# A change to a kernel

A Trainium2 kernel in raw Bass. Each change is traced through the code before it is run; then its result is given, and at the end why.

## The inputs

From the reference program:

~~~python
kernel_name = 'mk_seq_postln_d1_jaxref_r8_812c93'
~~~

The reference program's inputs, by name, type and shape:

~~~text
L0_attn_hidden_states: float32 [4, 256, 256]
L0_attn_W_in: float32 [10304, 256]
L0_attn_conv_w: float32 [6144, 4]
L0_attn_conv_b: float32 [6144]
L0_attn_dt_bias: float32 [64]
L0_attn_A_log: float32 [64]
L0_attn_D: float32 [64]
L0_attn_norm_weight: float32 [4096]
L0_attn_W_out: float32 [256, 4096]
L0_ffn_sim_matrix: float32 [256, 32]
L0_ffn_gates: float32 [32]
L0_ffn_w_q: float32 [32, 64, 256]
L0_ffn_w_k: float32 [32, 64, 256]
L0_ffn_w_v: float32 [32, 64, 256]
L0_ffn_o_weights: float32 [32, 64, 256]
~~~

## The kernel

This version passes the check below. Parts that the changes do not touch are left out, as marked.

~~~python
from contextlib import ExitStack
import concourse.bass as bass
from concourse import mybir
F32 = mybir.dt.float32
F32R = mybir.dt.float32r
BF16 = mybir.dt.bfloat16
ALU = mybir.AluOpType
ACT = mybir.ActivationFunctionType
AX_X = mybir.AxisListType.X
P = 128
BATCH, SEQ, DM = 4, 256, 256
TOK = BATCH * SEQ
NTT = TOK // P
KT = DM // P
HEADS, HD, NSTATE, GROUPS = 64, 64, 128, 8
HG = HEADS // GROUPS
PAIRS = HG // 2
GCH = HG * HD
XT = GCH // P
CONV_T = XT + 2
NT = CONV_T + XT
TAPS = 4
BLK = 3 * P
NPART = 3
HALF = TOK // 2
EPS = 1e-5
EXPERTS, EH = 32, 64
QUART = 4
EHQ = EH // QUART
TOPK = EXPERTS // 2
NEG = -3.4028234663852886e38
CONV_U = 2 * CONV_T
GATE_U = 2 * XT
UNITS = CONV_U + GATE_U
QS = BATCH * PAIRS
MISC = ([("x0", 0), ("x1", 0), ("s", 0), ("x0", 1), ("x1", 1), ("s", 1), ("q", 0), ("o", 0)]
        + [("x0", 2), ("x1", 2), ("s", 2), ("q", 1), ("o", 1)]
        + [("x0", 3), ("x1", 3), ("s", 3), ("q", 2), ("o", 2), ("q", 3), ("o", 3)])
MISCS = len(MISC)
MISC_AT = {use: i for i, use in enumerate(MISC)}
DT_STEPS, CS_STEPS, LN2 = 3, 29, 47
LN1, V_SEQ, V_NORM, V_EXP, V_ROUTE = 19, 28, 29, 46, 50
CONSTS = 15
def kernel_body(nc, xT, x_rows, w_in, w_dt, conv_wb, dt_bias, a_log, d_norm,
                          w_out, sim, gates, w_v, w_o, out):
    with ExitStack() as ctx:
        def sb(name, shape, dt=F32):
            return ctx.enter_context(nc.sbuf_tensor(name, shape, dt))
        def sem(name):
            return ctx.enter_context(nc.semaphore(name))
        cs_l_dram = nc.dram_tensor("cs_l_dram", (BATCH, NPART, HEADS, BLK), BF16, kind="Internal").ap()
        cs_s_dram = nc.dram_tensor("cs_s_dram", (BATCH, NPART, HEADS, SEQ), BF16, kind="Internal").ap()
# ... lines 53 to 57 left out
        conv = [sb(f"conv{k}", [P, CONV_T * TOK]) for k in range(2)]
        gate = sb("gate", [P, XT * TOK])
        xdt = [sb(f"xdt{k}", [P, 2, GCH]) for k in range(2)]
# ... lines 61 to 69 left out
        wo_nw = sb("wo_nw", [P, XT, DM])
        acc = sb("acc", [P, NTT, DM])
        res = sb("res", [P, NTT, DM])
        dt_tok = sb("dt_tok", [P, NTT, HEADS])
        ident = sb("ident", [P, P])
# ... lines 75 to 98 left out
        mean_w = sb("mean_w", [P, 1])
        def head_rows(t, k, w=TOK):
            return t[0:HEADS, k * TOK:k * TOK + w]
        sp_abs, dt_T, abar, cs1, rest = (head_rows(conv[1], k) for k in range(5))
# ... lines 103 to 112 left out
        NB = EHQ * QUART * BATCH
# ... lines 114 to 118 left out
        def bank(name):
            return ctx.enter_context(nc.psum_tensor(name, [P, 512], F32))
        proj = [bank("proj0"), bank("proj1")]
        lmat = ctx.enter_context(nc.psum_tensor("lmat", [P, 2, 512], F32))
# ... lines 123 to 130 left out
        cs_stored = sem("cs_stored")
# ... lines 132 to 144 left out
        proj_ready = sem("proj_ready")
        tap_done = sem("tap_done")
        conv_done = sem("conv_done")
        gate_done = sem("gate_done")
        silu_done = sem("silu_done")
        misc_ready = sem("misc_ready")
        misc_free = sem("misc_free")
# ... lines 152 to 157 left out
        gated = sem("gated")
# ... lines 159 to 162 left out
        wo_scaled = sem("wo_scaled")
# ... lines 164 to 171 left out
        def misc_no(g, kind, b):
            return g * MISCS + MISC_AT[(kind, b)]
        def misc_bank(kind, b):
            return misc[MISC_AT[(kind, b)] % 2]
        def conv_tile(k, j):
            return conv[k][:, j * TOK:(j + 1) * TOK]
        block = ctx.enter_context(nc.Block())
        @block.sync
        def _(sp):
# ... lines 181 to 200 left out
            def load_cs(g, b):
                h = slice(HG * g, HG * g + HG) if isinstance(g, int) else bass.ds(HG * g, HG)
                sp.dma_start(cs_l[b % 2][0:NPART, :, :], cs_l_dram[b, :, h, :]).then_inc(cs_loaded[b % 2], 16)
                sp.dma_start(cs_s[b % 2][NPART:2 * NPART, :, :], cs_s_dram[b, :, h, :]) \
                    .then_inc(cs_loaded[b % 2], 16)
            load_cs(0, 0)
            load_cs(0, 1)
            def step(g, k, weights, next_group):
                if weights:
                    sp.wait_ge(conv_done, CONV_U * (g + 1))
                    sp.dma_start(taps_of[k][:, :, :], conv_wb[g + 2]).then_inc(taps_loaded[k], 16)
                    sp.wait_ge(w_lo_done, 2 * g + 4)
                    sp.dma_start(w_raw[:, 0:NT * KT * P], w_in[g + 2]).then_inc(w_loaded, 16)
                if next_group:
                    sp.wait_ge(gated, 1 + BATCH * g)
                    sp.dma_start(dnw[1 - k][:, :, :], d_norm[g + 1]).then_inc(dnw_loaded[1 - k], 16)
                    sp.wait_ge(wo_scaled, g + 1)
                    sp.dma_start(wo_raw[:, :, :], w_out[g + 1]).then_inc(wo_loaded, 16)
                for b in range(BATCH):
                    if not next_group and b >= 2:
                        continue
                    sp.wait_ge(l_ready, QS * g + PAIRS * (b + 1))
                    if b < 2:
                        load_cs(g, b + 2)
                    else:
                        load_cs(g + 1, b - 2)
# ... lines 227 to 229 left out
            step(GROUPS - 2, 0, False, True)
            sp.wait_ge(gated, 1 + BATCH * (GROUPS - 1))
            for q in range(QUART):
                sp.dma_start(wv_sb[32 * q:32 * q + 32], w_v[:, EHQ * q:EHQ * (q + 1), :]).then_inc(experts_loaded, 16)
# ... lines 234 to 243 left out
        def _(pe):
            def unit(n, u):
                j, half = (u // 2, u % 2) if u < CONV_U else \
                    (CONV_T + (u - CONV_U) % XT, (u - CONV_U) // XT)
                if u == 0:
                    pe.wait_ge(w_lo_done, 2 * n + 1)
                if u == CONV_U:
                    pe.wait_ge(w_lo_done, 2 * n + 2)
                if u in (0, 1):
                    if not (isinstance(n, int) and n == 0):
                        pe.wait_ge(gate_done, GATE_U * n - 1 + u)
                elif u < CONV_U + 2:
                    pe.wait_ge(conv_done, CONV_U * n + u - 1)
                else:
                    pe.wait_ge(gate_done, GATE_U * n + u - CONV_U - 1)
                parts = [(w, x, k) for k in range(KT) for w, x in ((w_hi, x_hi), (w_hi, x_lo), (w_lo, x_hi))]
                for i, (w, x, k) in enumerate(parts):
                    mm = pe.matmul(proj[u % 2][:, :], lhsT=w[:, j, k, :],
                                   rhs=x[:, k, half * HALF:(half + 1) * HALF],
                                   start=(i == 0), stop=(i == len(parts) - 1))
                mm.then_inc(proj_ready, 1)
            def misc_wait(g, kind, b):
                pe.wait_ge(misc_free, misc_no(g, kind, b) + 1)
            def turn_and_score(g, k, b):
                if b == 0:
                    pe.wait_ge(silu_done, 3 * g + 3)
                for c in range(2):
                    misc_wait(g, f"x{c}", b)
                    for j in range(XT):
                        mm = pe.transpose(misc_bank(f"x{c}", b)[:, j * P:(j + 1) * P],
                                          conv_tile(k, j)[:, b * SEQ + c * P:b * SEQ + (c + 1) * P], ident[:, :])
                    mm.then_inc(misc_ready, 1)
                misc_wait(g, "s", b)
                bt, ct = conv_tile(k, XT), conv_tile(k, XT + 1)
                t0 = b * SEQ
                pe.matmul(misc_bank("s", b)[:, 0:SEQ], lhsT=bt[:, t0:t0 + P], rhs=ct[:, t0:t0 + SEQ],
                          start=True, stop=True)
                pe.matmul(misc_bank("s", b)[:, SEQ:BLK], lhsT=bt[:, t0 + P:t0 + SEQ],
                          rhs=ct[:, t0 + P:t0 + SEQ], start=True, stop=True).then_inc(misc_ready, 1)
            def differences(g, q):
                b, p = q // PAIRS, q % PAIRS
                if p == 0:
                    pe.wait_ge(cs_loaded[b % 2], 32 * (2 * g + b // 2 + 1))
                pe.wait_ge(mix_done, QS * g + q + 1)
                for i in range(2):
                    h = 2 * p + i
                    pe.matmul(lmat[:, i, 0:SEQ], lhsT=cs_s[b % 2][:, h, 0:P],
                              rhs=cs_l[b % 2][:, h, 0:SEQ], start=True, stop=True)
                    mm = pe.matmul(lmat[:, i, SEQ:BLK], lhsT=cs_s[b % 2][:, h, P:SEQ],
                                   rhs=cs_l[b % 2][:, h, SEQ:BLK], start=True, stop=True)
                mm.then_inc(l_ready, 1)
            def mixed(g, q):
                b, p = q // PAIRS, q % PAIRS
                pe.wait_ge(mix_done, QS * g + q + 2)
                pe.wait_ge(y_free, QS * g + q + 1)
                yp = yps[q % 2]
                for i in range(2):
                    ch = slice((2 * p + i) * HD, (2 * p + i + 1) * HD)
                    pe.matmul(yp[i * HD:(i + 1) * HD, P:SEQ], lhsT=xdt[b % 2][:, 1, ch],
                              rhs=mix[q % 2][:, i, SEQ:BLK], start=True, stop=False,
                              skip_group_check=True)
                for i in range(2):
                    ch = slice((2 * p + i) * HD, (2 * p + i + 1) * HD)
                    mm = pe.matmul(yp[i * HD:(i + 1) * HD, 0:SEQ], lhsT=xdt[b % 2][:, 0, ch],
                                   rhs=mix[q % 2][:, i, 0:SEQ], start=False, stop=True,
                                   skip_group_check=True)
                mm.then_inc(y_ready, 1)
            def project_out(g, b):
                misc_wait(g, "q", b)
                pe.wait_ge(sqsum_done, BATCH * g + b + 1)
                for t in range(2):
                    mm = pe.matmul(misc_bank("q", b)[:, t:t + 1], lhsT=sq_sum[:, t * P:(t + 1) * P],
                                   rhs=ones[:, 0:1], start=True, stop=True)
                mm.then_inc(misc_ready, 1)
                misc_wait(g, "o", b)
                if b == 0:
                    pe.wait_ge(wo_scaled, g + 1)
                for t in range(2):
                    for j in range(XT):
                        mm = pe.matmul(misc_bank("o", b)[:, t * DM:(t + 1) * DM],
                                       lhsT=y[b % 2][:, j, t * P:(t + 1) * P], rhs=wo_nw[:, j, :],
                                       start=(j == 0), stop=(j == XT - 1))
                mm.then_inc(misc_ready, 1)
            def step(g, k, project):
                turn_and_score(g, k, 0)
                for q in range(QS):
                    b, p = q // PAIRS, q % PAIRS
                    if p == 3 and b + 1 < BATCH:
                        turn_and_score(g, k, b + 1)
                    if p == 2 and b >= 1:
                        project_out(g, b - 1)
                    differences(g, q)
                    if q >= 1:
                        mixed(g, q - 1)
                    if project and q < CONV_U:
                        unit(g + 1, q)
                mixed(g, QS - 1)
                if project:
                    for u in range(CONV_U, CONV_U + XT):
                        unit(g + 1, u)
                project_out(g, BATCH - 1)
                if project:
                    for u in range(CONV_U + XT, UNITS):
                        unit(g + 1, u)
            pe.wait_ge(x_lo_done, 1)
            pe.wait_ge(small_loaded, 16 * 5)
            for half in range(2):
                for k in range(KT):
                    mm = pe.matmul(proj[half][0:HEADS, :], lhsT=wdt[:, k, :],
                                   rhs=x_raw[:, k, half * HALF:(half + 1) * HALF],
                                   start=(k == 0), stop=(k == KT - 1))
                mm.then_inc(dt_ps, 1)
            pe.wait_ge(consts, CONSTS)
            pe.wait_ge(v_step, DT_STEPS)
            for t in range(NTT):
                mm = pe.transpose(misc[0][:, t * HEADS:(t + 1) * HEADS], dt_T[:, t * P:(t + 1) * P],
                                  ident[0:HEADS, 0:HEADS])
            mm.then_inc(dt_ps, 1)
            for u in range(UNITS):
                unit(0, u)
            with pe.Fori(0, (GROUPS - 2) // 2) as i:
                step(2 * i, 0, True)
                step(2 * i + 1, 1, True)
            step(GROUPS - 2, 0, True)
            step(GROUPS - 1, 1, False)
            for t in range(NTT):
                pe.wait_ge(tail_v, LN1 + t)
# ... lines 371 to 375 left out
                if t % 2 == 1:
                    mm.then_inc(tail_pe, 1)
            for k in range(KT):
                for b in range(BATCH):
                    for t in range(2):
                        mm = pe.matmul(yps[0][:, k * BATCH + b:k * BATCH + b + 1],
                                       lhsT=acc[:, 2 * b + t, k * P:(k + 1) * P], rhs=mean_w[:, :],
                                       start=(t == 0), stop=(t == 1))
            mm.then_inc(tail_pe, 1)
            pe.wait_ge(tail_v, V_SEQ)
            for k in range(KT):
# ... lines 387 to 391 left out
            for k in range(KT):
                mm = pe.matmul(yps[1][0:BATCH, 64:65], lhsT=seqsq[:, k, :], rhs=ones[:, 0:1],
                               start=(k == 0), stop=(k == KT - 1))
            mm.then_inc(tail_pe, 1)
            pe.wait_ge(tail_v, V_ROUTE)
            for w in range(2):
                mm = pe.matmul(yps[0][:, 16 + w * BATCH:16 + (w + 1) * BATCH],
                               lhsT=small[:, 12 + 4 * w:16 + 4 * w, :], rhs=ident[0:BATCH, 0:BATCH],
                               start=True, stop=True)
            mm.then_inc(tail_pe, 1)
            pe.wait_ge(tail_v, V_ROUTE + 2)
            pe.wait_ge(experts_loaded, 16 * 2 * QUART)
            for w, src, dst in ((0, wv_sb, misc[0]), (1, wo_sb, misc[1])):
                for k in range(KT):
                    for h in range(EHQ):
                        c0 = (k * EHQ + h) * QUART * BATCH
                        mm = pe.matmul(dst[:, c0:c0 + QUART * BATCH], lhsT=src[:, h, k * P:(k + 1) * P],
                                       rhs=route[:, w, :, :], start=True, stop=True)
                mm.then_inc(tail_pe, 1)
            for b in range(BATCH):
                if b == 0:
# ... lines 413 to 415 left out
                for k in range(KT):
                    mm = pe.matmul(proj[b % 2][0:EH, 0:SEQ], lhsT=wvT[:, k, :, b],
                                   rhs=x1T[:, k, b * SEQ:(b + 1) * SEQ], start=(k == 0), stop=(k == KT - 1))
                mm.then_inc(tail_pe, 1)
                if b == 1:
                    pe.wait_ge(tail_v, V_ROUTE + 3)
                    for bb in range(BATCH):
                        for k in range(KT):
                            mm = pe.transpose(lmat[0:EH, bb // 2, (bb % 2) * DM + k * P:(bb % 2) * DM + (k + 1) * P],
                                              woT[:, k, :, bb], ident[:, :])
                    mm.then_inc(wo_turned, 1)
            pe.wait_ge(tail_v, V_ROUTE + 4)
            for t in range(NTT):
# ... lines 429 to 435 left out
        def _(act):
            def split_hi(n, part):
                lo, hi = (0, CONV_T) if part == 0 else (CONV_T, NT)
                act.wait_ge(w_loaded, 16 * n + 16)
                if not (isinstance(n, int) and n == 0):
                    act.wait_ge(proj_ready, UNITS * n - (GATE_U if part == 0 else 0))
                act.activation(w_hi[:, lo:hi, :, :].rearrange("p t k c -> p (t k c)"),
                               w_raw[:, lo * KT * P:hi * KT * P], ACT.Copy).then_inc(w_hi_done, 1)
            def first_tap(n, k, u, loads):
                j, half = u // 2, u % 2
                if u == 0 and not (isinstance(n, int) and n < 1):
                    act.wait_ge(gated, 1 + BATCH * (n - 1))
                if u == 0:
                    act.wait_ge(taps_loaded[k], 16 * (loads + 1))
                act.wait_ge(proj_ready, UNITS * n + u + 1)
                act.activation(conv_tile(k, j)[:, half * HALF:(half + 1) * HALF], proj[u % 2][:, :], ACT.Identity,
                               bias=taps_of[k][:, j, TAPS:TAPS + 1],
                               scale=taps_of[k][:, j, TAPS - 1:TAPS]).then_inc(tap_done, 1)
            def silus(n, k):
                for i in range(3):
                    act.wait_ge(conv_done, CONV_U * n + 4 * (i + 1))
                    v = conv[k][:, 2 * i * TOK:2 * (i + 1) * TOK]
                    act.activation(v, v, ACT.Silu).then_inc(silu_done, 1)
            def gates_of(n, half):
                if not (isinstance(n, int) and n == 0):
                    act.wait_ge(gated, 1 + BATCH * (n - 1) + 2 * half + 2)
                elif half == 0:
                    act.wait_ge(cs_stored, 2 * 16 * BATCH)
                for j in range(XT):
                    u = half * XT + j
                    act.wait_ge(proj_ready, UNITS * n + CONV_U + u + 1)
                    act.activation(gate[:, j * TOK + half * HALF:j * TOK + (half + 1) * HALF],
                                   proj[u % 2][:, :], ACT.Silu).then_inc(gate_done, 1)
            def square(g, b):
                act.wait_ge(gated, 1 + BATCH * g + b + 1)
                act.activation(squares[:, :, :], y[b % 2][:, :, :], ACT.Square).then_inc(sq_done, 1)
            def step(turn, k, project, split):
                g = 2 * turn + k
                for q in range(QS):
                    b, p = q // PAIRS, q % PAIRS
                    act.wait_ge(l_ready, QS * g + q + 1)
                    diag = lmat[:, :, 0:BLK].rearrange("p i (c l) -> p i c l", c=3)[:, :, 0:3:2, :]
                    act.activation(diag, diag, ACT.Relu).then_inc(relu_done, 1)
                    act.wait_ge(relu_done, QS * g + q + 1)
                    act.activation(lmat[:, :, 0:BLK], lmat[:, :, 0:BLK], ACT.Exp, scale=-1.0).then_inc(exp_done, 1)
                    if p == 1 and b >= 1:
                        square(g, b - 1)
                    if project and q < CONV_U:
                        first_tap(g + 1, 1 - k, q, turn + k)
                if split:
                    split_hi(g + 2, 0)
                if project:
                    silus(g + 1, 1 - k)
                    gates_of(g + 1, 0)
                square(g, BATCH - 1)
                if project:
                    gates_of(g + 1, 1)
                if split:
                    split_hi(g + 2, 1)
            act.wait_ge(x_loaded, 16)
            act.activation(x_hi[:, :, :], x_raw, ACT.Copy).then_inc(x_hi_done, 1)
            split_hi(0, 0)
            split_hi(0, 1)
# ... lines 499 to 507 left out
            act.wait_ge(a_step, 4)
            act.activation(sp_abs, sp_abs, ACT.Ln, bias=1.0).then_inc(a_step, 1)
            act.activation(simsq[:, :, :], simw[:, :, :], ACT.Square).then_inc(a_step, 1)
            act.activation(sig[:, :], sig[:, :], ACT.Sigmoid).then_inc(a_step, 1)
            for u in range(CONV_U):
                first_tap(0, 0, u, 0)
            silus(0, 0)
            gates_of(0, 0)
            gates_of(0, 1)
            split_hi(1, 0)
            split_hi(1, 1)
            with act.Fori(0, (GROUPS - 2) // 2) as i:
                step(i, 0, True, True)
                step(i, 1, True, True)
            step(GROUPS // 2 - 1, 0, True, False)
            step(GROUPS // 2 - 1, 1, False, False)
            for b in range(BATCH):
                act.wait_ge(tail_pe, b + 1)
                act.activation(x1T[:, :, b * SEQ:(b + 1) * SEQ],
                               proj[b % 2][:, :].rearrange("p (k t) -> p k t", k=KT), ACT.Copy).then_inc(tail_a, 1)
            act.wait_ge(tail_v, V_EXP)
            act.activation(small[:, 9, :], small[:, 8, :], ACT.Exp).then_inc(a_step, 1)
# ... lines 530 to 532 left out
            for b in range(BATCH):
                act.wait_ge(tail_pe, 10 + b)
                act.activation(comb[:, b, :], proj[b % 2][0:EH, 0:SEQ], ACT.Copy).then_inc(tail_a, 1)
        @block.vector
        def _(dve):
            steps = [0]
            def chain(ins):
                steps[0] += 1
                ins.then_inc(v_step, 1)
                dve.wait_ge(v_step, steps[0])
            def taps(n, k, u):
                j, half = u // 2, u % 2
                dve.wait_ge(tap_done, CONV_U * n + u + 1)
                src = proj[u % 2][:, :].rearrange("p (b t) -> p b t", t=SEQ)
                dst = conv_tile(k, j)[:, half * HALF:(half + 1) * HALF].rearrange("p (b t) -> p b t", t=SEQ)
                for s in range(1, TAPS):
                    ins = dve.scalar_tensor_tensor(
                        out=dst[:, :, s:SEQ], in0=src[:, :, 0:SEQ - s], scalar=taps_of[k][:, j, TAPS - 1 - s:TAPS - s],
                        in1=dst[:, :, s:SEQ], op0=ALU.mult, op1=ALU.add)
                    if s < TAPS - 1:
                        ins.then_inc(tap_step, 1)
                        dve.wait_ge(tap_step, (TAPS - 2) * (CONV_U * n + u) + s)
                    else:
                        ins.then_inc(conv_done, 1)
            def take_x_and_score(g, b):
                for c in range(2):
                    dve.wait_ge(misc_ready, misc_no(g, f"x{c}", b) + 1)
                    src = misc_bank(f"x{c}", b)[:, :].rearrange("p (h c) -> p h c", h=HG)
                    h0 = bass.ds(HG * g, HG) if not isinstance(g, int) else slice(HG * g, HG * g + HG)
                    dts = dt_tok[:, 2 * b + c, h0].unsqueeze(2).to_broadcast([P, HG, HD])
                    dve.tensor_tensor(xdt[b % 2][:, c, :].rearrange("p (h c) -> p h c", h=HG), src, dts,
                                      ALU.mult).then_inc(misc_free, 1)
                dve.wait_ge(misc_ready, misc_no(g, "s", b) + 1)
                dve.tensor_tensor(score[b % 2][:, :], misc_bank("s", b)[:, 0:BLK], mask[:, :],
                                  ALU.mult).then_inc(misc_free, 1)
                dve.wait_ge(misc_free, misc_no(g, "s", b) + 3)
            def mixing(g, q):
                b = q // PAIRS
                dve.wait_ge(exp_done, QS * g + q + 1)
                dve.tensor_tensor(mix[q % 2][:, :, :], lmat[:, :, 0:BLK],
                                  score[b % 2][:, :].unsqueeze(1).to_broadcast([P, 2, BLK]),
                                  ALU.mult).then_inc(mix_done, 1)
            def take_y(g, k, q):
                b, p = q // PAIRS, q % PAIRS
                dve.wait_ge(y_ready, QS * g + q + 1)
                ins = dve.scalar_tensor_tensor(
                    out=y[b % 2][:, p, :], in0=conv_tile(k, p)[:, b * SEQ:(b + 1) * SEQ], scalar=dnw[k][:, 0, p:p + 1],
                    in1=yps[q % 2][:, 0:SEQ], op0=ALU.mult, op1=ALU.add)
                ins.then_inc(y_free, 1)
            def take_var(g, b):
                dve.wait_ge(misc_ready, misc_no(g, "q", b) + 1)
                dve.tensor_scalar(var[b % 2][:, :], misc_bank("q", b)[:, 0:2], 1.0 / GCH, EPS,
                                  ALU.mult, ALU.add).then_inc(misc_free, 1)
            def take_out(g, b):
                dve.wait_ge(misc_ready, misc_no(g, "o", b) + 1)
                dve.wait_ge(rstd_done, BATCH * g + b + 1)
                dve.wait_ge(acc_done, BATCH * g + b + 1)
                for t in range(2):
                    a = acc[:, 2 * b + t, :]
                    ins = dve.scalar_tensor_tensor(out=a, in0=misc_bank("o", b)[:, t * DM:(t + 1) * DM],
                                                   scalar=rstd[b % 2][:, t:t + 1], in1=a,
                                                   op0=ALU.mult, op1=ALU.add)
                    ins.then_inc(acc_done if t == 0 else misc_free, 1)
            def step(turn, k, project):
                g = 2 * turn + k
                dve.wait_ge(dnw_loaded[k], 16 * (turn + 1))
                take_x_and_score(g, 0)
                for q in range(QS):
                    b, p = q // PAIRS, q % PAIRS
                    if p == 3:
                        if b >= 1:
                            take_out(g, b - 1)
                        if b + 1 < BATCH:
                            take_x_and_score(g, b + 1)
                    if p == 2 and b >= 1:
                        take_var(g, b - 1)
                    mixing(g, q)
                    if q >= 1:
                        take_y(g, k, q - 1)
                    if project and q < CONV_U:
                        taps(g + 1, 1 - k, q)
                take_y(g, k, QS - 1)
                take_var(g, BATCH - 1)
                take_out(g, BATCH - 1)
            dve.memset(acc[:, :, :], 0.0).then_inc(acc_done, BATCH)
            dve.memset(mean_w[:, :], 1.0 / SEQ).then_inc(misc_free, 2)
            dve.memset(mhalf[:, :], -0.5).then_inc(mix_done, 1)
            dve.memset(top[:, :, :], 0.0).then_inc(y_free, 2)
            dve.wait_ge(a_step, 2)
            dve.wait_ge(small_loaded, 16 * 5)
            for half in range(2):
# ... lines 624 to 653 left out
            dve.wait_ge(dt_ps, 3)
            dve.tensor_copy(dt_tok[:, :, :].rearrange("p t h -> p (t h)"), misc[0][:, :]).then_inc(v_step, 1)
            steps[0] += 1
            dve.wait_ge(v_step, steps[0])
            for u in range(CONV_U):
                taps(0, 0, u)
            with dve.Fori(0, (GROUPS - 2) // 2) as i:
                step(i, 0, True)
                step(i, 1, True)
            step(GROUPS // 2 - 1, 0, True)
            step(GROUPS // 2 - 1, 1, False)
            tv = [0]
            def tail(ins, wait=True):
                tv[0] += 1
                ins.then_inc(tail_v, 1)
                if wait:
                    dve.wait_ge(tail_v, tv[0])
            dve.wait_ge(res_loaded, 16)
            dve.wait_ge(misc_free, GROUPS * MISCS + 2)
            tail(dve.tensor_tensor(acc[:, :, :], acc[:, :, :], res[:, :, :], ALU.add))
            for t in range(NTT):
# ... lines 675 to 680 left out
            for t in range(NTT):
                tail(dve.tensor_scalar(acc[:, t, :], acc[:, t, :], bna[:, t, 0:1], lnr[:, t:t + 1],
                                       ALU.subtract, ALU.mult), wait=False)
            dve.wait_ge(tail_pe, 5)
            tail(dve.tensor_copy(seqT[:, :, :].rearrange("p k b -> p (k b)"), yps[0][:, 0:KT * BATCH]))
# ... lines 686 to 739 left out
            dve.wait_ge(v_step, steps[0])
            dve.tensor_scalar(lnv[:, :], bna[:, :, 1], EPS, None, ALU.add).then_inc(v_step, 1)
            steps[0] += 1
            assert steps[0] == LN2, steps[0]
            dve.wait_ge(tail_p, 3)
            for t in range(NTT):
                dve.tensor_scalar(x2[:, t, :], x2[:, t, :], bna[:, t, 0:1], lnr[:, t:t + 1],
                                  ALU.subtract, ALU.mult).then_inc(normed, 1)
        @block.gpsimd
        def _(pool):
            def split_lo(n, part):
                lo, hi = (0, CONV_T) if part == 0 else (CONV_T, NT)
                pool.wait_ge(w_hi_done, 2 * n + 1 + part)
                pool.tensor_tensor(w_lo[:, lo:hi, :, :].rearrange("p t k c -> p (t k c)"),
                                   w_raw[:, lo * KT * P:hi * KT * P],
                                   w_hi[:, lo:hi, :, :].rearrange("p t k c -> p (t k c)").bitcast(F32),
                                   ALU.subtract).then_inc(w_lo_done, 1)
            def scale_out_weights(g, k, loads):
                pool.wait_ge(dnw_loaded[k], 16 * (loads + 1))
                pool.wait_ge(wo_loaded, 16 * g + 16)
                pool.tensor_tensor(wo_nw[:, :, :], wo_raw[:, :, :],
                                   dnw[k][:, 1, :].unsqueeze(2).to_broadcast([P, XT, DM]),
                                   ALU.mult).then_inc(wo_scaled, 1)
            def gate_y(g, b):
                pool.wait_ge(y_free, QS * g + PAIRS * (b + 1) + 2)
                if b % 2 == 0:
                    pool.wait_ge(gate_done, GATE_U * g + XT * (b // 2 + 1))
                gv = gate[:, :].rearrange("p (j t) -> p j t", j=XT)[:, :, b * SEQ:(b + 1) * SEQ]
                pool.tensor_tensor(y[b % 2][:, :, :], y[b % 2][:, :, :], gv, ALU.mult).then_inc(gated, 1)
                pool.wait_ge(sq_done, BATCH * g + b + 1)
                pool.tensor_tensor(sq_half[:, :, :], squares[:, 0:2, :], squares[:, 2:4, :], ALU.add) \
                    .then_inc(pool_step, 1)
                pool.wait_ge(pool_step, BATCH * g + b + 1)
                pool.tensor_tensor(sq_sum[:, :], sq_half[:, 0, :], sq_half[:, 1, :], ALU.add).then_inc(sqsum_done, 1)
            def root(g, b):
                pool.wait_ge(misc_free, misc_no(g, "q", b) + 3)
                pool.tensor_tensor(rstd[b % 2][:, :], var[b % 2][:, :], mhalf[:, 0:2], ALU.pow) \
                    .then_inc(rstd_done, 1)
            def step(turn, k, split, next_group):
                g = 2 * turn + k
                for b in range(BATCH):
                    gate_y(g, b)
                    if b == BATCH - 1 and split:
                        split_lo(g + 2, 0)
                    root(g, b)
                if split:
                    split_lo(g + 2, 1)
                if next_group:
                    pool.wait_ge(misc_ready, misc_no(g, "o", BATCH - 1) + 1)
                    scale_out_weights(g + 1, 1 - k, turn + k)
            pool.memset(ident[:, :], 0.0).then_inc(consts, 1)
            pool.memset(mask[:, :], 1.0).then_inc(consts, 1)
            pool.memset(ones[:, :], 1.0).then_inc(consts, 1)
            pool.memset(quarter[:, :], 0.0).then_inc(consts, 1)
            for k in range(2):
# ... lines 795 to 812 left out
            scale_out_weights(0, 0, 0)
            pool.memset(small[:, :, :], 0.0).then_inc(gated, 1)
            split_lo(1, 0)
            split_lo(1, 1)
# ... lines 817 to 830 left out
def kernel(L0_attn_hidden_states, L0_attn_W_in, L0_attn_conv_w, L0_attn_conv_b, L0_attn_dt_bias, L0_attn_A_log,
# ... lines 832 to 840 left out
    def by_group(a, tiles):
        return a.reshape(GROUPS, tiles, P, *a.shape[1:])
    w_all = np.concatenate([by_group(x_w, XT), by_group(b_w, 1), by_group(c_w, 1), by_group(z_w, XT)], axis=1)
    w_all = w_all.reshape(GROUPS, NT, P, KT, P).transpose(0, 4, 1, 3, 2).reshape(GROUPS, P, NT * KT * P)
    taps = np.concatenate([np.asarray(L0_attn_conv_w), np.asarray(L0_attn_conv_b)[:, None]], axis=1)
# ... lines 846 to 848 left out
    arrays = {
# ... lines 850 to 859 left out
        "gates": np.tile(np.asarray(L0_ffn_gates).reshape(1, EXPERTS), (BATCH, 1)),
# ... lines 861 to 865 left out
    for name, a in arrays.items():
        arrays[name] = a = np.ascontiguousarray(a)
        args.append(nc.dram_tensor(name, a.shape, mybir.dt.from_np(a.dtype), kind="ExternalInput").ap())
    out = nc.dram_tensor("out", (BATCH, SEQ, DM), F32, kind="ExternalOutput").ap()
# ... lines 870 to 873 left out
~~~

## The check

Each version is built for the chip and then run in the instruction-level simulator with its race detector on. The run must end, and the outputs must be finite and agree with the reference within bounds. A version can fail by a data race, a semaphore race, a deadlock, NaN or inf, wrong values, a read of memory that it has not written, or a refusal by the build. The simulator fills memory that was never written with NaN and refuses most reads of bytes that still belong to an earlier tile.

## Change 1, to the kernel above

~~~diff
--- before.py
+++ after.py
@@ -33,9 +33,14 @@
 GATE_U = 2 * XT
 UNITS = CONV_U + GATE_U
 QS = BATCH * PAIRS
-MISC = ([("x0", 0), ("x1", 0), ("s", 0), ("x0", 1), ("x1", 1), ("s", 1), ("q", 0), ("o", 0)]
-        + [("x0", 2), ("x1", 2), ("s", 2), ("q", 1), ("o", 1)]
-        + [("x0", 3), ("x1", 3), ("s", 3), ("q", 2), ("o", 2), ("q", 3), ("o", 3)])
+BESIDE = [
+    [("u", 0), ("x0", 1), ("u", 1)], [("x1", 1), ("u", 2)], [("s", 1), ("u", 3)], [("u", 4)],
+    [("x0", 2), ("u", 5)], [("x1", 2), ("u", 6)], [("s", 2), ("u", 7)], [("q", 0), ("oa", 0)],
+    [("ob", 0), ("x0", 3)], [("x1", 3), ("u", 8)], [("s", 3), ("u", 9)], [("q", 1), ("oa", 1)],
+    [("ob", 1)], [("u", 10)], [("u", 11)], [("q", 2), ("oa", 2)],
+]
+MISC = ([("x0", 0), ("x1", 0), ("s", 0)]
+        + [use for step in BESIDE for use in step if use[0] not in ("u", "ob")] + [("q", 3), ("oa", 3)])
 MISCS = len(MISC)
 MISC_AT = {use: i for i, use in enumerate(MISC)}
 DT_STEPS, CS_STEPS, LN2 = 3, 29, 47
@@ -264,15 +269,15 @@
                 mm.then_inc(proj_ready, 1)
             def misc_wait(g, kind, b):
                 pe.wait_ge(misc_free, misc_no(g, kind, b) + 1)
-            def turn_and_score(g, k, b):
-                if b == 0:
+            def turn(g, k, b, c):
+                if b == 0 and c == 0:
                     pe.wait_ge(silu_done, 3 * g + 3)
-                for c in range(2):
-                    misc_wait(g, f"x{c}", b)
-                    for j in range(XT):
-                        mm = pe.transpose(misc_bank(f"x{c}", b)[:, j * P:(j + 1) * P],
-                                          conv_tile(k, j)[:, b * SEQ + c * P:b * SEQ + (c + 1) * P], ident[:, :])
-                    mm.then_inc(misc_ready, 1)
+                misc_wait(g, f"x{c}", b)
+                for j in range(XT):
+                    mm = pe.transpose(misc_bank(f"x{c}", b)[:, j * P:(j + 1) * P],
+                                      conv_tile(k, j)[:, b * SEQ + c * P:b * SEQ + (c + 1) * P], ident[:, :])
+                mm.then_inc(misc_ready, 1)
+            def scores(g, k, b):
                 misc_wait(g, "s", b)
                 bt, ct = conv_tile(k, XT), conv_tile(k, XT + 1)
                 t0 = b * SEQ
@@ -308,43 +313,63 @@
                                    rhs=mix[q % 2][:, i, 0:SEQ], start=False, stop=True,
                                    skip_group_check=True)
                 mm.then_inc(y_ready, 1)
-            def project_out(g, b):
+            def sum_squares(g, b):
                 misc_wait(g, "q", b)
                 pe.wait_ge(sqsum_done, BATCH * g + b + 1)
                 for t in range(2):
                     mm = pe.matmul(misc_bank("q", b)[:, t:t + 1], lhsT=sq_sum[:, t * P:(t + 1) * P],
                                    rhs=ones[:, 0:1], start=True, stop=True)
                 mm.then_inc(misc_ready, 1)
-                misc_wait(g, "o", b)
-                if b == 0:
-                    pe.wait_ge(wo_scaled, g + 1)
-                for t in range(2):
-                    for j in range(XT):
-                        mm = pe.matmul(misc_bank("o", b)[:, t * DM:(t + 1) * DM],
-                                       lhsT=y[b % 2][:, j, t * P:(t + 1) * P], rhs=wo_nw[:, j, :],
-                                       start=(j == 0), stop=(j == XT - 1))
-                mm.then_inc(misc_ready, 1)
+            def project_out(g, b, t):
+                if t == 0:
+                    misc_wait(g, "oa", b)
+                    if b == 0:
+                        pe.wait_ge(wo_scaled, g + 1)
+                for j in range(XT):
+                    mm = pe.matmul(misc_bank("oa", b)[:, t * DM:(t + 1) * DM],
+                                   lhsT=y[b % 2][:, j, t * P:(t + 1) * P], rhs=wo_nw[:, j, :],
+                                   start=(j == 0), stop=(j == XT - 1))
+                if t == 1:
+                    mm.then_inc(misc_ready, 1)
+            def open_group(g, k):
+                turn(g, k, 0, 0)
+                turn(g, k, 0, 1)
+                scores(g, k, 0)
+                differences(g, 0)
             def step(g, k, project):
-                turn_and_score(g, k, 0)
                 for q in range(QS):
-                    b, p = q // PAIRS, q % PAIRS
-                    if p == 3 and b + 1 < BATCH:
-                        turn_and_score(g, k, b + 1)
-                    if p == 2 and b >= 1:
-                        project_out(g, b - 1)
-                    differences(g, q)
                     if q >= 1:
+                        differences(g, q)
                         mixed(g, q - 1)
-                    if project and q < CONV_U:
-                        unit(g + 1, q)
+                    for what, i in BESIDE[q]:
+                        if what == "u":
+                            if project:
+                                unit(g + 1, i)
+                        elif what in ("x0", "x1"):
+                            turn(g, k, i, int(what[1]))
+                        elif what == "s":
+                            scores(g, k, i)
+                        elif what == "q":
+                            sum_squares(g, i)
+                        else:
+                            project_out(g, i, ("oa", "ob").index(what))
+                if project:
+                    unit(g + 1, CONV_U)
+                project_out(g, BATCH - 2, 1)
                 mixed(g, QS - 1)
                 if project:
-                    for u in range(CONV_U, CONV_U + XT):
+                    unit(g + 1, CONV_U + 1)
+                if project:
+                    for u in range(CONV_U + 2, CONV_U + 6):
                         unit(g + 1, u)
-                project_out(g, BATCH - 1)
+                sum_squares(g, BATCH - 1)
+                project_out(g, BATCH - 1, 0)
                 if project:
-                    for u in range(CONV_U + XT, UNITS):
-                        unit(g + 1, u)
+                    unit(g + 1, CONV_U + 6)
+                project_out(g, BATCH - 1, 1)
+                if project:
+                    unit(g + 1, CONV_U + 7)
+                    open_group(g + 1, 1 - k)
             pe.wait_ge(x_lo_done, 1)
             pe.wait_ge(small_loaded, 16 * 5)
             for half in range(2):
@@ -361,6 +386,7 @@
             mm.then_inc(dt_ps, 1)
             for u in range(UNITS):
                 unit(0, u)
+            open_group(0, 0)
             with pe.Fori(0, (GROUPS - 2) // 2) as i:
                 step(2 * i, 0, True)
                 step(2 * i + 1, 1, True)
@@ -451,28 +477,47 @@
                 act.activation(conv_tile(k, j)[:, half * HALF:(half + 1) * HALF], proj[u % 2][:, :], ACT.Identity,
                                bias=taps_of[k][:, j, TAPS:TAPS + 1],
                                scale=taps_of[k][:, j, TAPS - 1:TAPS]).then_inc(tap_done, 1)
-            def silus(n, k):
-                for i in range(3):
-                    act.wait_ge(conv_done, CONV_U * n + 4 * (i + 1))
-                    v = conv[k][:, 2 * i * TOK:2 * (i + 1) * TOK]
-                    act.activation(v, v, ACT.Silu).then_inc(silu_done, 1)
-            def gates_of(n, half):
-                if not (isinstance(n, int) and n == 0):
-                    act.wait_ge(gated, 1 + BATCH * (n - 1) + 2 * half + 2)
-                elif half == 0:
-                    act.wait_ge(cs_stored, 2 * 16 * BATCH)
-                for j in range(XT):
-                    u = half * XT + j
-                    act.wait_ge(proj_ready, UNITS * n + CONV_U + u + 1)
-                    act.activation(gate[:, j * TOK + half * HALF:j * TOK + (half + 1) * HALF],
-                                   proj[u % 2][:, :], ACT.Silu).then_inc(gate_done, 1)
+            def silu(n, k, i):
+                act.wait_ge(conv_done, CONV_U * n + 4 * (i + 1))
+                v = conv[k][:, 2 * i * TOK:2 * (i + 1) * TOK]
+                act.activation(v, v, ACT.Silu).then_inc(silu_done, 1)
+            def gate_unit(n, u):
+                half, j = u // XT, u % XT
+                if j == 0:
+                    if not (isinstance(n, int) and n == 0):
+                        act.wait_ge(gated, 1 + BATCH * (n - 1) + 2 * half + 2)
+                    elif half == 0:
+                        act.wait_ge(cs_stored, 2 * 16 * BATCH)
+                act.wait_ge(proj_ready, UNITS * n + CONV_U + u + 1)
+                act.activation(gate[:, j * TOK + half * HALF:j * TOK + (half + 1) * HALF],
+                               proj[u % 2][:, :], ACT.Silu).then_inc(gate_done, 1)
+            def silus_and_gates(n, k, last):
+                gate_unit(n, 0)
+                gate_unit(n, 1)
+                silu(n, k, 0)
+                gate_unit(n, 2)
+                gate_unit(n, 3)
+                silu(n, k, 1)
+                if last is not None:
+                    square(*last)
+                gate_unit(n, 4)
+                gate_unit(n, 5)
+                silu(n, k, 2)
+                gate_unit(n, 6)
+                gate_unit(n, 7)
             def square(g, b):
                 act.wait_ge(gated, 1 + BATCH * g + b + 1)
                 act.activation(squares[:, :, :], y[b % 2][:, :, :], ACT.Square).then_inc(sq_done, 1)
             def step(turn, k, project, split):
                 g = 2 * turn + k
+                def first_taps(q):
+                    for what, u in BESIDE[q]:
+                        if what == "u" and project:
+                            first_tap(g + 1, 1 - k, u, turn + k)
                 for q in range(QS):
                     b, p = q // PAIRS, q % PAIRS
+                    if q >= 1:
+                        first_taps(q - 1)
                     act.wait_ge(l_ready, QS * g + q + 1)
                     diag = lmat[:, :, 0:BLK].rearrange("p i (c l) -> p i c l", c=3)[:, :, 0:3:2, :]
                     act.activation(diag, diag, ACT.Relu).then_inc(relu_done, 1)
@@ -480,16 +525,13 @@
                     act.activation(lmat[:, :, 0:BLK], lmat[:, :, 0:BLK], ACT.Exp, scale=-1.0).then_inc(exp_done, 1)
                     if p == 1 and b >= 1:
                         square(g, b - 1)
-                    if project and q < CONV_U:
-                        first_tap(g + 1, 1 - k, q, turn + k)
+                first_taps(QS - 1)
                 if split:
                     split_hi(g + 2, 0)
                 if project:
-                    silus(g + 1, 1 - k)
-                    gates_of(g + 1, 0)
-                square(g, BATCH - 1)
-                if project:
-                    gates_of(g + 1, 1)
+                    silus_and_gates(g + 1, 1 - k, (g, BATCH - 1))
+                else:
+                    square(g, BATCH - 1)
                 if split:
                     split_hi(g + 2, 1)
             act.wait_ge(x_loaded, 16)
@@ -511,9 +553,7 @@
             act.activation(sig[:, :], sig[:, :], ACT.Sigmoid).then_inc(a_step, 1)
             for u in range(CONV_U):
                 first_tap(0, 0, u, 0)
-            silus(0, 0)
-            gates_of(0, 0)
-            gates_of(0, 1)
+            silus_and_gates(0, 0, None)
             split_hi(1, 0)
             split_hi(1, 1)
             with act.Fori(0, (GROUPS - 2) // 2) as i:
@@ -554,20 +594,21 @@
                         dve.wait_ge(tap_step, (TAPS - 2) * (CONV_U * n + u) + s)
                     else:
                         ins.then_inc(conv_done, 1)
-            def take_x_and_score(g, b):
-                for c in range(2):
-                    dve.wait_ge(misc_ready, misc_no(g, f"x{c}", b) + 1)
-                    src = misc_bank(f"x{c}", b)[:, :].rearrange("p (h c) -> p h c", h=HG)
-                    h0 = bass.ds(HG * g, HG) if not isinstance(g, int) else slice(HG * g, HG * g + HG)
-                    dts = dt_tok[:, 2 * b + c, h0].unsqueeze(2).to_broadcast([P, HG, HD])
-                    dve.tensor_tensor(xdt[b % 2][:, c, :].rearrange("p (h c) -> p h c", h=HG), src, dts,
-                                      ALU.mult).then_inc(misc_free, 1)
+            def take_x(g, b, c):
+                dve.wait_ge(misc_ready, misc_no(g, f"x{c}", b) + 1)
+                src = misc_bank(f"x{c}", b)[:, :].rearrange("p (h c) -> p h c", h=HG)
+                h0 = bass.ds(HG * g, HG) if not isinstance(g, int) else slice(HG * g, HG * g + HG)
+                dts = dt_tok[:, 2 * b + c, h0].unsqueeze(2).to_broadcast([P, HG, HD])
+                dve.tensor_tensor(xdt[b % 2][:, c, :].rearrange("p (h c) -> p h c", h=HG), src, dts,
+                                  ALU.mult).then_inc(misc_free, 1)
+            def take_score(g, b):
                 dve.wait_ge(misc_ready, misc_no(g, "s", b) + 1)
                 dve.tensor_tensor(score[b % 2][:, :], misc_bank("s", b)[:, 0:BLK], mask[:, :],
                                   ALU.mult).then_inc(misc_free, 1)
-                dve.wait_ge(misc_free, misc_no(g, "s", b) + 3)
             def mixing(g, q):
                 b = q // PAIRS
+                if q % PAIRS == 0:
+                    dve.wait_ge(misc_free, misc_no(g, "s", b) + 3)
                 dve.wait_ge(exp_done, QS * g + q + 1)
                 dve.tensor_tensor(mix[q % 2][:, :, :], lmat[:, :, 0:BLK],
                                   score[b % 2][:, :].unsqueeze(1).to_broadcast([P, 2, BLK]),
@@ -584,36 +625,51 @@
                 dve.tensor_scalar(var[b % 2][:, :], misc_bank("q", b)[:, 0:2], 1.0 / GCH, EPS,
                                   ALU.mult, ALU.add).then_inc(misc_free, 1)
             def take_out(g, b):
-                dve.wait_ge(misc_ready, misc_no(g, "o", b) + 1)
+                dve.wait_ge(misc_ready, misc_no(g, "oa", b) + 1)
                 dve.wait_ge(rstd_done, BATCH * g + b + 1)
                 dve.wait_ge(acc_done, BATCH * g + b + 1)
                 for t in range(2):
                     a = acc[:, 2 * b + t, :]
-                    ins = dve.scalar_tensor_tensor(out=a, in0=misc_bank("o", b)[:, t * DM:(t + 1) * DM],
+                    ins = dve.scalar_tensor_tensor(out=a, in0=misc_bank("oa", b)[:, t * DM:(t + 1) * DM],
                                                    scalar=rstd[b % 2][:, t:t + 1], in1=a,
                                                    op0=ALU.mult, op1=ALU.add)
                     ins.then_inc(acc_done if t == 0 else misc_free, 1)
             def step(turn, k, project):
                 g = 2 * turn + k
                 dve.wait_ge(dnw_loaded[k], 16 * (turn + 1))
-                take_x_and_score(g, 0)
+                def all_taps(q):
+                    for what, u in BESIDE[q]:
+                        if what == "u" and project:
+                            taps(g + 1, 1 - k, u)
+                def take(q):
+                    for what, b in BESIDE[q]:
+                        if what in ("x0", "x1"):
+                            take_x(g, b, int(what[1]))
+                        elif what == "s":
+                            take_score(g, b)
+                        elif what == "q":
+                            take_var(g, b)
+                        elif what == "ob":
+                            take_out(g, b)
                 for q in range(QS):
-                    b, p = q // PAIRS, q % PAIRS
-                    if p == 3:
-                        if b >= 1:
-                            take_out(g, b - 1)
-                        if b + 1 < BATCH:
-                            take_x_and_score(g, b + 1)
-                    if p == 2 and b >= 1:
-                        take_var(g, b - 1)
+                    if q >= 1:
+                        all_taps(q - 1)
                     mixing(g, q)
                     if q >= 1:
                         take_y(g, k, q - 1)
-                    if project and q < CONV_U:
-                        taps(g + 1, 1 - k, q)
+                        take(q - 1)
+                all_taps(QS - 1)
+                take(QS - 1)
                 take_y(g, k, QS - 1)
+                take_out(g, BATCH - 2)
                 take_var(g, BATCH - 1)
                 take_out(g, BATCH - 1)
+                if project:
+                    open_group(g + 1)
+            def open_group(g):
+                take_x(g, 0, 0)
+                take_x(g, 0, 1)
+                take_score(g, 0)
             dve.memset(acc[:, :, :], 0.0).then_inc(acc_done, BATCH)
             dve.memset(mean_w[:, :], 1.0 / SEQ).then_inc(misc_free, 2)
             dve.memset(mhalf[:, :], -0.5).then_inc(mix_done, 1)
@@ -657,6 +713,7 @@
             dve.wait_ge(v_step, steps[0])
             for u in range(CONV_U):
                 taps(0, 0, u)
+            open_group(0)
             with dve.Fori(0, (GROUPS - 2) // 2) as i:
                 step(i, 0, True)
                 step(i, 1, True)
@@ -785,7 +842,7 @@
                 if split:
                     split_lo(g + 2, 1)
                 if next_group:
-                    pool.wait_ge(misc_ready, misc_no(g, "o", BATCH - 1) + 1)
+                    pool.wait_ge(misc_ready, misc_no(g, "oa", BATCH - 1) + 1)
                     scale_out_weights(g + 1, 1 - k, turn + k)
             pool.memset(ident[:, :], 0.0).then_inc(consts, 1)
             pool.memset(mask[:, :], 1.0).then_inc(consts, 1)
~~~

### Trace

1. The hunks in order.
- Constants: `BESIDE` (16 rows) added; `MISC` rebuilt, "o" becomes "oa"/"ob".
- PE: `turn_and_score` becomes `turn` and `scores`; `project_out` becomes `sum_squares` plus two halves; `open_group` added; `step` reordered. Touches `misc`, `proj`, `lmat`, `yps`, and `misc_ready`, `misc_free`, `l_ready`.
- PE prologue: `open_group(0, 0)`.
- - ACT: `silu`, `gate_unit`, `silus_and_gates`; `first_taps` moves to the top of the next iteration; `square(g, 3)` stays between gates 3 and 4. Touches `conv`, `gate`, `squares`.
- DVE: `take_x`, `take_score`, the score wait moved into `mixing`; takes and taps delayed by one iteration; `open_group`.
- Pool: waits on "oa".

2. Table. Rows of `BESIDE`: 4+4+4+4 = 16 = QS. Its "u" entries run 0 to 11 in order, and CONV_U = 12. `MISC` is 3+15+2 = 20 entries: x0,x1,s of batch 0 at 0-2; batch 1 at 3-5; batch 2 at 6-8; q0 9, oa0 10; batch 3 at 11-13; q1 14, oa1 15, q2 16, oa2 17, q3 18, oa3 19. MISCS stays 20, so the tail's `GROUPS * MISCS + 2` = 162 still matches. Printed uses of "o" are all renamed; unseen lines are not judged.

3. Do PE and DVE walk the uses in the same order? On PE "oa" counts only at t == 1: `if t == 1: mm.then_inc(misc_ready, 1)`. For oa0 that is row 8, before x0 3, so index 10 is counted before 11. oa1 is counted in row 12, before q2; oa2 after row 15, before q3. DVE skips "oa" and takes at "ob": `take(7)` var 0, `take(8)` out 0 then x0 3, `take(15)` var 2, then `take_out(g, 2)`, var 3, out 3, then x0, x1, s of g+1. The orders are identical.

4. Bank reuse. `misc_wait` asks for `misc_no + 1` with two initial frees, so use n needs use n-2 freed, which is the previous user of that bank. x0 3 (11, bank 1) needs q0 (9). The second half of oa0 goes into bank 0 without a wait, but its bank is still held: DVE reads only after index 10 is counted. The halves use columns 0:256 and 256:512; the t = 0 chain is finished before t = 1 begins with `start`, and the Trainium skill's PSUM page says that clears bits, not data. Banks stay separate.

5. First trip for waits that circle. Before the loop PE has done `differences(g, 0)`, so ACT at q = 0 gets `l_ready` 16g+1. DVE `mixing(0)` waits `misc_free` 20g+5 = 2 + 20g + 3, given by its own `open_group`. PE row 0 runs u0, x0 1 (needs x1 0 free: 20g+4, met), u1. At PE q = 1, `differences(1)` needs `mixing(0)`, which depends on nothing of q = 1. ACT then runs taps u0, u1 before its `l_ready` wait, and the units these need are already issued in row 0. DVE runs `all_taps(0)` before `mixing(1)`; PE's u2 in row 1 waits `conv_done` 12n+1, supplied there. No circle.

6. Middle trip. PE row 7: q0 needs index 7 freed, in `take(5)` at DVE q = 6, and `square(g, 0)` from ACT q = 5. oa0 needs s2 (8) freed, in `take(6)` at DVE q = 7. That iteration needs `differences(7)`, `mixed(6)` and tap u7, all issued by PE before row 7's entries. Row 8's x0 3 needs `take_var(0)`, at DVE q = 8, which needs `differences(8)` and `mixed(7)`, again earlier on PE. Row 11: oa1 needs s3 (13), `take(10)` at q = 11, fine in the same way. ACT's `square(2)` at q = 13 needs `gate_y(2)`, which follows `root(1)`, which needs `take(11)` at DVE q = 12; PE has supplied q1 in row 11. Progress holds.

7. End of a group. Row 15's q2 uses `square(2)`; oa2 needs oa1, taken at DVE q = 13. Unit 12 needs `conv_done` +11, met by u10. ACT gates 0-3 need units 12-15, and PE issues through 17 before `sum_squares(3)`. That one needs `square(3)`, which ACT reaches after gate 3 and silu 1. It needs `gate_y(3)`: Pool's `root(2)` (var 2 in `take(15)`) and `take_y(15)`, which needs `mixed(15)`, before unit 13 on PE. Gate 4 needs `gated` 4g+5 and unit 16. Unit 18 needs gate 4; oa3 needs `take_out(2)`; unit 19 needs gate 5. Pool's `split_lo(g + 2, 0)` before `root(3)` needs `split_hi(g + 2, 0)`, already issued by ACT ahead of the gates. `open_group(g + 1)` needs silu 2, before gate 6. SP's load of cs for g+1, batch 0, follows `l_ready` 16g+12, so `differences(g + 1, 0)` is fed. Nothing closes into a loop.

8. Is `y[0]` overwritten while project_out still reads it? On DVE `take_y(8)` now precedes `take_out(0)`. But `take_y(8)` waits `y_ready` 16g+9 from `mixed(8)`, at PE q = 9, after both halves of batch 0 (rows 7 and 8). The Trainium skill's TensorE page states that matmuls start and complete in program order, so that count implies the reads have ended. Batch 1: `mixed(12)` at q = 13 follows row 12. Batches 2 and 3 are followed by `mixed(g + 1, 0)` and `mixed(g + 1, 4)`. Square and gating are covered through `sqsum_done`, which PE waited for.

9. `xdt` and `score`. `xdt[0]` is rewritten for batch 2 after row 4's transposes, which follow `mixed(3)`, the last reader. `xdt[1]` for batch 3 follows `mixed(7)` in row 8. The next group's first follows `mixed(15)`. `score[0]` for batch 2 comes with row 6, after `mixed(5)` had waited for `mixing(5)`. Reading the fresh score needs its write completed: `if q % PAIRS == 0` waits 20g+8 at q = 4, 20g+11 at q = 8, 20g+16 at q = 12, each exactly 2 plus the uses through s. `mixed` inherits the `xdt` completion through `mix_done`.

10. `mix`, `lmat`, small buffers. `mixing(q)` follows `differences(q)`, which PE issues after `mixed(q - 2)`. `differences(g + 1, 0)` waits `mix_done` 16(g+1)+1, the last mixing of g. `sq_sum` is rewritten only after `root(b)`'s `misc_free` wait, which means PE's product was taken. `rstd[0]` for batch 2 follows free index 16, beyond `take_out(0)` at 10. `wo_nw` is rescaled after `misc_ready` 20g+20, counted at the last half of oa3.

11. ACT's new order. Gate half 0 waits `gated` 4g+3, batches 0 and 1; half 1 waits 4g+5. Each is at j == 0, and unit order is still 0 to 7, so `gate_done` counts keep their meaning. For group 0 the `cs_stored` wait now precedes the silus; those stores are in lines left out, while the printed DVE code finishes its chain before taps, so no printed line makes them await silus. `square` is defined below `silus_and_gates` but before any call.

12. Edges. The dynamic loop covers groups 0 to 5; `open_group` runs for 1 to 6 there, for 7 from `step(6)`, and not from `step(7)`. Initial `misc[0]` held dt columns, but `silu_done` 3 follows taps, which follow the `dt_tok` copy. No operand kind is new and no space is added.

13. Weighing: no fault was found on any printed path. The riskiest new access is `take_y(8)` writing `y[0]` before `take_out(0)`; it is closed by `dve.wait_ge(y_ready, QS * g + q + 1)`, since `mixed(8)` follows project_out on PE. Left-out loads remain a small doubt. The version is expected to pass.

Verdict before the run: it passes the check (chance of passing: 88 in 100).

### Result

The version passed the check.

## Why change 1 passed

A near version deadlocked:

~~~text
DeadlockException: Deadlock detected!
simulate(): machine quiescent with 10 timeline(s) still parked — deadlock:
  Core 0: PE waits for DVE, DVE waits for ACT, ACT waits for PE.
  The program has branches, so an instruction said to be still to come may never run.
  Core 0: PE is stuck at I-730 (EventSemaphore, just before kernel.py:329): misc_free (Sem129) is 10 and must be >= 11. DVE I-3520 (TensorTensor, kernel.py:600) adds 1 on each pass of its loop, and DVE is stuck in that loop at I-3665; 76 more instructions would add to it.
[cut]
~~~

From that version to this one:

~~~diff
--- before.py
+++ after.py
@@ -36,7 +36,7 @@
 BESIDE = [
     [("u", 0), ("x0", 1), ("u", 1)], [("x1", 1), ("u", 2)], [("s", 1), ("u", 3)], [("u", 4)],
-    [("x0", 2), ("u", 5)], [("x1", 2), ("u", 6)], [("s", 2), ("q", 0), ("oa", 0)], [("ob", 0)],
-    [("x0", 3), ("u", 7)], [("x1", 3), ("u", 8)], [("s", 3), ("q", 1), ("oa", 1)], [("ob", 1), ("u", 9)],
-    [("u", 10)], [("u", 11)], [("q", 2), ("oa", 2)], [("ob", 2)],
+    [("x0", 2), ("u", 5)], [("x1", 2), ("u", 6)], [("s", 2), ("u", 7)], [("q", 0), ("oa", 0)],
+    [("ob", 0), ("x0", 3)], [("x1", 3), ("u", 8)], [("s", 3), ("u", 9)], [("q", 1), ("oa", 1)],
+    [("ob", 1)], [("u", 10)], [("u", 11)], [("q", 2), ("oa", 2)],
 ]
 MISC = ([("x0", 0), ("x1", 0), ("s", 0)]
@@ -356,6 +356,8 @@
                 if project:
                     unit(g + 1, CONV_U)
+                project_out(g, BATCH - 2, 1)
+                mixed(g, QS - 1)
+                if project:
                     unit(g + 1, CONV_U + 1)
-                mixed(g, QS - 1)
                 if project:
                     for u in range(CONV_U + 2, CONV_U + 6):
@@ -660,4 +662,5 @@
                 take(QS - 1)
                 take_y(g, k, QS - 1)
+                take_out(g, BATCH - 2)
                 take_var(g, BATCH - 1)
                 take_out(g, BATCH - 1)
~~~

The place that could most easily break is the spacing of uses in `BESIDE`. PE reaches use n only when use n-2 is freed: `misc_wait` asks for `misc_no + 1`, and two frees are given at the start. DVE frees row r, for r below 15, in `take(r)`, one iteration later, after `mixing(r + 1)`. That mixing needs `differences(r + 1)`, which PE issues only after row r. So for a use in a row before 15, use n-2 must stand in an earlier row, where an "oa" use counts in the row of its "ob", since DVE frees it there. This rule comes from the code.

The near version has `[("s", 2), ("q", 0), ("oa", 0)]` in row 6. There "s" 2 is use 8 and "oa" 0 is use 10. The message has `misc_free` at 10 with 11 needed: 2 initial frees plus uses 0 to 7, so use 8 is missing. Its `take(6)` follows `mixing(7)`, hence `l_ready` from `differences(7)`, behind the stalled PE. That matches PE on DVE, DVE on ACT, ACT on PE; row 6 has no "u" there, so the only DVE wait on ACT between `take(5)` and `take(6)` is the `exp_done` wait in `mixing(7)`.

The passing rows `[("s", 2), ("u", 7)], [("q", 0), ("oa", 0)]` put use 10 after `differences(7)`. "s" 3 (13) and "oa" 1 (15) shared row 10 in the near version and are parted the same way; that second stall was not run.

The trace in hindsight. Step 6 decided it: "oa0 needs s2 (8) freed, in `take(6)` at DVE q = 7", with `differences(7)` issued by PE before row 7, and the same for "oa1 needs s3 (13)". The near version breaks exactly this.

Step 13 ranked the `y[0]` overwrite as riskiest, while the near run shows the slot distance as the delicate place; step 6 had closed it.

Step 11 rested partly on left-out `cs_stored` code, and step 2 left unseen uses of "o" open; the simulator pass settles both for this check, along with the left-out loads of step 13. A chip run: not run.

To carry over. When the uses of two banks, taken in turn, are spread over pipelined steps and the consumer frees a step's uses only after the next step's work, check for every use that the one two places earlier is freed with an earlier step.
